# A change to a kernel

A Trainium2 kernel in Tile for eight cores. Each change is traced through the code before it is run; then its result is given, and at the end why.

## The inputs

From the reference program:

~~~python
kernel_name = 'mk_conv_preact_d2_conv_nchw96_a0aab5'
~~~

The reference program's inputs, by name, type and shape, before any split over the cores:

~~~text
x: bfloat16 [8, 96, 256, 256]
L0_conv_qkv_w: bfloat16 [288, 96, 1, 1]
L0_conv_qkv_dw_w: bfloat16 [288, 1, 3, 3]
L0_conv_proj_w: bfloat16 [96, 96, 1, 1]
L1_conv_w1: bfloat16 [24, 96]
L1_conv_gamma: bfloat16 [24]
L1_conv_beta: bfloat16 [24]
L1_conv_running_mean: bfloat16 [24]
L1_conv_running_var: bfloat16 [24]
L1_conv_w2: bfloat16 [864, 24]
L1_conv_b2: bfloat16 [864]
L1_conv_bias: bfloat16 [96]
~~~

## The kernel

This version passes the check below. Lines that stand in the diff are not repeated here, as marked.

~~~python
# ... lines 1 to 3 stand in the diff
from concourse import mybir
from concourse.libnrt import PhysicalAddress, get_dma_mask_from_physical, logical_to_physical_core_id
BF = mybir.dt.bfloat16
F32 = mybir.dt.float32
ALU = mybir.AluOpType
ACT = mybir.ActivationFunctionType
AX = mybir.AxisListType
B, C, H, W = 8, 96, 256, 256
NC = 8
RB = H // NC
PW = 262
XR = RB + 4
BR, BC = 8, 10
IR, IC = BR + 2, BC + 2
NI, NO = IR * IC, BR * BC
NRB, NJ = RB // BR, 26
NT = 2 * NJ
SZ = 240
def input_shard_spec():
    return {}
def kernel(tc, ins, outs):
    nc = tc.nc
# ... lines 26 to 31 stand in the diff
        for j in range(C):
            if i // 3 == j // 3:
                gmat_np[i, j] = 1.0 / (3 * NC)
    sel_np = np.zeros((C, 48), np.float32)
    for i in range(48):
        sel_np[48 + i, i] = 1.0
    hm_np = np.full((48, 48), -30000.0, np.float32)
    for i in range(48):
        for j in range(48):
            if i // 16 == j // 16:
                hm_np[i, j] = 0.0
    delta_np = np.zeros((24, 81), np.float32)
    for t in range(9):
        delta_np[:, t * 9 + t] = 1.0
    sbig_np = np.zeros((9, SZ), np.float32)
    for t in range(9):
        sbig_np[t, 96 + (t // 3) * IC + (t % 3)] = 1.0
    cm_np = np.ones((NO, 1), np.float32)
# ... lines 50 to 55 stand in the diff
    packed = np.zeros((128, 1024), np.float32)
# ... lines 57 to 69 stand in the diff
        tc.sbuf_pool(name="small", bufs=2) as sp,
        tc.psum_pool(name="pbig", bufs=3) as pb,
# ... lines 72 to 86 stand in the diff
            a = sp.tile(shape, F32, name="rq_a", tag=f"rqa{shape[1]}")
            y = sp.tile(shape, F32, name="rq_y", tag=f"rqy{shape[1]}")
            nc.vector.tensor_scalar(out=t[:], in0=v.bitcast(I32), scalar1=1, scalar2=None, op0=ALU.logical_shift_right)
            nc.vector.tensor_scalar(out=y[:].bitcast(I32), in0=t[:], scalar1=-1.0, scalar2=float(0x5F3759DF), op0=ALU.mult, op1=ALU.add)
            for i in range(3):
# ... lines 92 to 97 stand in the diff
        nc.sync.dma_start(out=hmask[:], in_=d_mask[bass.ds(pid, 1), :, :].rearrange("o p f -> (o p) f"))
        ys = [cp.tile([NI, C, NT], BF, name=f"y{i}") for i in range(2)]
        lflat = ys[0][:].rearrange("p c t -> p (c t)")
        lpos = [0]
        def lview(shape):
            n = int(np.prod(shape[1:]))
            v = lflat[: shape[0], lpos[0] : lpos[0] + n]
            lpos[0] += n + n % 2
            return v.rearrange("p (a b) -> p a b", a=shape[1]) if len(shape) == 3 else v
        def k(name, rows=None):
            p0, r, n = cols[name]
            return tb[: (rows or r), p0 : p0 + n]
        identb = cp.tile([128, 128], BF, name="identb")
        nc.vector.tensor_copy(out=identb[:], in_=k("ident"))
        sbig = cp.tile([9, SZ], BF, name="sbig")
        nc.vector.tensor_copy(out=sbig[:], in_=k("sbig"))
        wn = lview([C, 3, C])
        qw = ins["L0_conv_qkv_w"].rearrange("o i a b -> o (i a b)")
        dn = lview([C, 3, 9])
        dw = ins["L0_conv_qkv_dw_w"].rearrange("o i a b -> o (i a b)")
        for src, dst in ((qw, wn), (dw, dn)):
            for g in range(2):
                nc.sync.dma_start(out=dst[0:48, g, :], in_=src[48 * g : 48 * g + 48, :])
                nc.sync.dma_start(out=dst[48:96, g, :], in_=src[96 + 48 * g : 96 + 48 * g + 48, :])
            nc.sync.dma_start(out=dst[:, 2, :], in_=src[192:288, :])
        pn = lview([C, C])
        nc.sync.dma_start(out=pn[:], in_=ins["L0_conv_proj_w"].rearrange("o i a b -> o (i a b)"))
        w1n = lview([24, C])
        nc.sync.dma_start(out=w1n[:], in_=ins["L1_conv_w1"][:, :])
        w2n = lview([C, 9, 24])
        nc.sync.dma_start(out=w2n[:], in_=ins["L1_conv_w2"].rearrange("(c t) j -> c t j", t=9))
        b2n = lview([C, 9])
        nc.sync.dma_start(out=b2n[:], in_=ins["L1_conv_b2"].rearrange("(c t) -> c t", t=9))
        vecs = lview([24, 4])
        for i, n in enumerate(("gamma", "beta", "running_mean", "running_var")):
            nc.sync.dma_start(out=vecs[:, i : i + 1], in_=ins["L1_conv_" + n].rearrange("(p o) -> p o", o=1))
        biasb = lview([C, 1])
        nc.sync.dma_start(out=biasb[:], in_=ins["L1_conv_bias"].rearrange("(p o) -> p o", o=1))
        dvrow = lview([1, C * 9])
        nc.sync.dma_start(out=dvrow[:], in_=dw[192:288, :].flatten().rearrange("(o n) -> o n", o=1))
        bias = cp.tile([C, 1], F32, name="bias")
        nc.vector.tensor_copy(out=bias[:], in_=biasb[:])
        vf = cp.tile([24, 4], F32, name="vf")
        nc.vector.tensor_copy(out=vf[:], in_=vecs[:])
        bna = cp.tile([24, 1], F32, name="bna")
        bnc = cp.tile([24, 1], F32, name="bnc")
        nc.vector.tensor_scalar(out=bnc[:], in0=vf[:, 3:4], scalar1=1e-5, scalar2=None, op0=ALU.add)
        rsqrt(bna[:], bnc[:], [24, 1])
        nc.vector.tensor_tensor(out=bna[:], in0=bna[:], in1=vf[:, 0:1], op=ALU.mult)
        nc.vector.tensor_tensor(out=bnc[:], in0=bna[:], in1=vf[:, 2:3], op=ALU.mult)
        nc.vector.tensor_tensor(out=bnc[:], in0=vf[:, 1:2], in1=bnc[:], op=ALU.subtract)
        def pe_t(dst, src, kk, m):
            pt = ps.tile([128, 512], F32, name="pt", tag="s")
            nc.tensor.matmul(pt[:m, :kk], lhsT=src, rhs=identb[:kk, :kk], start=True, stop=True)
            nc.vector.tensor_copy(out=dst, in_=pt[:m, :kk])
        wT = cp.tile([C, 3, C], BF, name="wT")
        dwT = cp.tile([9, 3, C], BF, name="dwT")
        for g in range(3):
            pe_t(wT[:, g, :], wn[:, g, :], C, C)
            pe_t(dwT[:, g, :], dn[:, g, :], C, 9)
        projT = cp.tile([48, 2, C], BF, name="projT")
        for g in range(2):
# ... lines 160 to 166 stand in the diff
        pe_t(b2T[:], b2n[:], C, 9)
        ones1 = cp.tile([1, 128], BF, name="ones1")
        nc.vector.memset(ones1[:], 1.0)
        dwb = cp.tile([97, 9, C], BF, name="dwb")
        for i in range(2):
            pt = ps.tile([128, 512], F32, name="pt", tag="s")
            nc.tensor.matmul(pt[:97, :432], lhsT=ones1[:, :97], rhs=dvrow[:, 432 * i : 432 * i + 432], start=True, stop=True)
            nc.vector.tensor_copy(out=dwb[:, :, 48 * i : 48 * i + 48].rearrange("p t v -> p v t"),
                                  in_=pt[:97, :432].rearrange("p (v t) -> p v t", t=9))
        def toeplitz(dst, rhs, nch):
            per = 512 // nch
            o = 0
            while o < NO:
                pt = pb.tile([128, 2, 512], F32, name="mm", tag="mm")
                n = min(2 * per, NO - o)
                for i in range(n):
                    r, cc = divmod(o + i, BC)
                    s = 96 - (r * IC + cc)
                    nc.tensor.matmul(pt[:NI, i // per, (i % per) * nch : (i % per + 1) * nch],
                                     lhsT=sbig[:, s : s + NI], rhs=rhs, start=True, stop=True)
                if n == 2 * per:
                    evac(dst[:, :, o : o + n].rearrange("p c (b i) -> p b i c", b=2),
                         pt[:NI, :, : per * nch].rearrange("p b (i c) -> p b i c", c=nch), n * nch)
                else:
                    for b0 in range(0, n, per):
                        m = min(per, n - b0)
                        evac(dst[:, :, o + b0 : o + b0 + m].rearrange("p c i -> p i c"),
                             pt[:NI, b0 // per, : m * nch].rearrange("p (i c) -> p i c", c=nch), m * nch)
                o += n
        T = cp.tile([NI, 3 * C * NO + 48], BF, name="T")
        nc.vector.memset(T[:, 3 * C * NO :], 0.0)
        for g in range(3):
            toeplitz(T[:, g * C * NO : (g + 1) * C * NO].rearrange("p (c o) -> p c o", o=NO), dwT[:, g, :], C)
# ... lines 200 to 224 stand in the diff
            a = cp.tile([48, C], BF, name=f"attn{g}")
            nc.vector.memset(a[:], 0.0)
            Ag.append(a)
        mcol = [cp.tile([C, 97], F32, name=f"mcol{i}") for i in range(2)]
        for m in mcol:
            nc.vector.memset(m[:], 0.0)
        def allgather(dst, src, nm):
            with tc.collective(replica_groups=group, shared_outs=[dst], sems=1, stream=nm) as cc:
# ... lines 233 to 239 stand in the diff
            pt = ps.tile([128, 512], F32, name="pt", tag="s")
            nc.tensor.matmul(pt[:C, 0:2], lhsT=k("gmat"), rhs=s[:, 0:2], start=True, stop=True)
            nc.vector.tensor_copy(out=s[:, 2:4], in_=pt[:C, 0:2])
            nc.vector.tensor_tensor(out=s[:, 5:6], in0=s[:, 2:3], in1=s[:, 2:3], op=ALU.mult)
            nc.vector.tensor_tensor(out=s[:, 5:6], in0=s[:, 3:4], in1=s[:, 5:6], op=ALU.subtract)
# ... lines 245 to 255 stand in the diff
            nc.vector.tensor_copy(out=ms[:, 0:1], in_=mv[:, 0:1])
            nc.vector.tensor_tensor(out=ms[:, 1:2], in0=mv[:, 0:1], in1=mv[:, 0:1], op=ALU.mult)
            nc.vector.tensor_tensor(out=ms[:, 1:2], in0=ms[:, 1:2], in1=mv[:, 1:2], op=ALU.add)
# ... lines 259 to 276 stand in the diff
            wrf = sp.tile([C, 3, C], F32, name="wrf", bufs=1)
            nc.vector.tensor_scalar(out=wrf[:], in0=wT[:], scalar1=s[:, 4:5], scalar2=None, op0=ALU.mult)
            mc = mcol[0]
            nc.vector.tensor_scalar(out=mc[:, 96:97], in0=s[:, 2:3], scalar1=-1.0, scalar2=None, op0=ALU.mult)
            pt = ps.tile([128, 512], F32, name="pt", tag="s")
            nc.tensor.matmul(pt[:97, : 3 * C], lhsT=mc[:], rhs=wrf[:].rearrange("p g c -> p (g c)"), start=True, stop=True)
            wr = sp.tile([97, 3, C], BF, name="wr")
            nc.vector.tensor_copy(out=wr[0:C, :, :], in_=wrf[:])
            nc.vector.tensor_copy(out=wr[96:97, :, :], in_=pt[96:97, : 3 * C].rearrange("p (g c) -> p g c", g=3))
# ... lines 286 to 313 stand in the diff
            zv = z[:, : NT * C].rearrange("p (t c) -> p t c", c=C)
            for c0 in range(0, C, 16):
                pt = pb.tile([128, 2, 512], F32, name="mm", tag="mm")
                for i in range(16):
                    o = base + (c0 + i) * NO
                    nc.tensor.matmul(pt[:, i // 8, (i % 8) * NT : (i % 8 + 1) * NT], lhsT=Tt[:, o : o + 128],
                                     rhs=y[:, c0 + i, :], start=True, stop=True)
                evac(zv[:, :, c0 : c0 + 16].rearrange("p t (b i) -> p b i t", b=2),
                     pt[:NO, :, : 8 * NT].rearrange("p b (i t) -> p b i t", t=NT), 16 * NT)
            return z
        def from_blocks(z, h, put, rls=(0, 1)):
            for rl in rls:
                rb = 2 * h + rl
                for j0, n in ((0, 9), (9, 9), (18, 8)):
                    wd = n * BC
                    pt = pb.tile([128, 2, 1024], BF, name="mmt", tag="mm")
                    pv = pt[:, 0, : BR * wd].rearrange("p (r w) -> p r w", r=BR)
                    for i in range(n):
                        t = rl * NJ + j0 + i
# ... lines 333 to 381 stand in the diff
                nc.tensor.matmul(pt[:C, 0, :512], lhsT=d["wv"][:, t, :],
                                 rhs=xa[:, dy : dy + RB + 2 : RB + 1, dx : dx + W],
# ... lines 384 to 394 stand in the diff
            nc.vector.tensor_reduce(out=g2[:], in_=d["gal"][:].rearrange("p r f -> p f r"), axis=AX.X, op=ALU.add)
            sm = sp.tile([C, 16], F32, name="sm")
            nc.vector.tensor_scalar(out=sm[:, 8:10], in0=g2[:, 48:98:49], scalar1=1e-24, scalar2=None, op0=ALU.max)
            rsqrt(sm[:, 10:12], sm[:, 8:10], [C, 2])
            for g in range(2):
                ri = sm[:, 10 + g : 11 + g]
                gs = sp.tile([C, 48], F32, name="gsc", bufs=1)
                nc.vector.tensor_scalar(out=gs[:], in0=g2[:, 49 * g : 49 * g + 48], scalar1=ri, scalar2=None, op0=ALU.mult)
                pt = ps.tile([128, 512], F32, name="pt", tag="s")
                nc.tensor.matmul(pt[:48, :48], lhsT=gs[:], rhs=k("sel"), start=True, stop=True)
                r4 = sm[0:48, 4 * g + 1 : 4 * g + 2]
                nc.vector.tensor_scalar(out=r4, in0=ri[0:48], scalar1=0.25, scalar2=None, op0=ALU.mult)
                lg = sp.tile([48, 48], F32, name="lg", bufs=1)
                nc.vector.scalar_tensor_tensor(out=lg[:], in0=pt[:48, :48], scalar=r4, in1=k("hm"), op0=ALU.mult, op1=ALU.add)
                mx = sm[0:48, 4 * g + 2 : 4 * g + 3]
                nc.vector.tensor_reduce(out=mx, in_=lg[:], axis=AX.X, op=ALU.max, negate=True)
                su = sm[0:48, 4 * g + 3 : 4 * g + 4]
                nc.scalar.activation(out=lg[:], in_=lg[:], func=ACT.Exp, bias=mx, scale=1.0, accum_out=su)
                nc.vector.reciprocal(out=su, in_=su)
                nc.vector.tensor_scalar(out=Ag[g][:, 48 * g : 48 * g + 48], in0=lg[:], scalar1=su, scalar2=None, op0=ALU.mult)
            pt = ps.tile([128, 512], F32, name="pt", tag="s")
            for g in range(2):
# ... lines 417 to 496 stand in the diff
                    n = 0
                    for r in range(1, NC):
# ... lines 499 to 537 stand in the diff
~~~

## The check

Each version is built for the chip and then run in the instruction-level simulator with its race detector on. The run must end, and the outputs must be finite and agree with the reference within bounds. A version can fail by a data race, a semaphore race, a deadlock, NaN or inf, wrong values, a read of memory that it has not written, or a refusal by the build. The simulator fills memory that was never written with NaN and refuses most reads of bytes that still belong to an earlier tile. Tile gives a tile its slot at its first write; tiles of one tag take their slots in the order in which the code first writes them, while other ready work may be reordered; a deadlock over slots is found when the kernel is built.

## Change 1, to the kernel above

~~~diff
--- before.py
+++ after.py
@@ -1,3 +1,4 @@
+import ml_dtypes
 import numpy as np
 import concourse.bass as bass
 import concourse.tile as tile
@@ -26,6 +27,7 @@
     x, out = ins["x"], outs[0]
     group = [list(range(NC))]
     pid = nc.sync.partition_id()
+    pid_a = nc.scalar.partition_id()
     ident_np = np.eye(128, dtype=np.float32)
     gmat_np = np.zeros((C, C), np.float32)
     for i in range(C):
@@ -50,6 +52,9 @@
     for p in range(NO):
         if p % BC >= 6:
             cm_np[p, 0] = 0.0
+    ctr_np = np.zeros((9, C), np.float32)
+    ctr_np[4, :] = 1.0
+    ones9_np = np.ones((C, 9), np.float32)
     mask_np = np.ones((NC, 128, 2), np.float32)
     mask_np[0, :, 0] = 0.0
     mask_np[7, :, 1] = 0.0
@@ -57,13 +62,19 @@
     cols = {}
     pos = 0
     for name, arr in (("ident", ident_np), ("gmat", gmat_np), ("sel", sel_np), ("hm", hm_np),
-                      ("delta", delta_np), ("sbig", sbig_np), ("cm", cm_np)):
+                      ("delta", delta_np), ("sbig", sbig_np), ("cm", cm_np),
+                      ("ctr", ctr_np), ("ones9", ones9_np)):
         packed[: arr.shape[0], pos : pos + arr.shape[1]] = arr
         cols[name] = (pos, arr.shape[0], arr.shape[1])
         pos += arr.shape[1]
     packed = packed[:, :pos].copy()
     d_packed = nc.inline_tensor(packed, name="k_consts")
     d_mask = nc.inline_tensor(mask_np, name="k_masks")
+    rows_np = np.zeros((NC, XR, PW), np.float32)
+    rows_np[:, :, 1:257] = 1.0
+    rows_np[0, 0:2] = 0.0
+    rows_np[7, XR - 2 :] = 0.0
+    d_rows = nc.inline_tensor(rows_np.reshape(NC, XR * PW).astype(ml_dtypes.bfloat16), name="k_rows")
     stage = [nc.dram_tensor(f"k_stage{b}", [C, H * W], BF) for b in range(B)]
     with (
         tc.sbuf_pool(name="const", bufs=1) as cp,
@@ -72,15 +83,32 @@
         tc.psum_pool(name="psmall", bufs=1) as ps,
     ):
         load = {"v": 0.0, "a": 0.0}
-        def evac(o, i, n, only=None):
-            cv, ca = n / 0.96 + 75, n / 1.2 + 60
-            e = only or ("v" if load["v"] + cv <= load["a"] + ca else "a")
-            if e == "v":
+        bg = []
+        later = []
+        def tick():
+            if bg:
+                bg.pop(0)()
+        def drain_bg():
+            while bg:
+                bg.pop(0)()
+        def flush():
+            while later:
+                later.pop(0)()
+        def evac(o, i, n, add=None, half=False):
+            tick()
+            cv, ca = n / (1.92 if half else 0.96) + 70, n / 1.2 + 55
+            if load["v"] + cv <= load["a"] + ca:
                 load["v"] += cv
-                nc.vector.tensor_copy(out=o, in_=i)
+                if add is None:
+                    nc.vector.tensor_copy(out=o, in_=i)
+                else:
+                    nc.vector.tensor_scalar(out=o, in0=i, scalar1=add, scalar2=None, op0=ALU.add)
             else:
                 load["a"] += ca
-                nc.scalar.copy(out=o, in_=i)
+                if add is None:
+                    nc.scalar.copy(out=o, in_=i)
+                else:
+                    nc.scalar.activation(out=o, in_=i, func=ACT.Identity, bias=add, scale=1.0)
         I32 = mybir.dt.int32
         def rsqrt(dst, v, shape):
             t = sp.tile(shape, I32, name="rq_i", tag=f"rqi{shape[1]}")
@@ -92,6 +120,17 @@
                 nc.vector.tensor_tensor(out=a[:], in0=y[:], in1=y[:], op=ALU.mult)
                 nc.vector.scalar_tensor_tensor(out=a[:], in0=a[:], scalar=-0.5, in1=v, op0=ALU.mult, op1=ALU.mult)
                 nc.vector.scalar_tensor_tensor(out=dst if i == 2 else y[:], in0=a[:], scalar=1.5, in1=y[:], op0=ALU.add, op1=ALU.mult)
+        xas = [cp.tile([97, XR, PW], BF, name=f"xa{i}") for i in range(3)]
+        def x_load(b):
+            xa = xas[b % 3]
+            st[b]["xa"] = xa
+            nc.sync.dma_start(out=xa[0:C, 2 : 2 + RB, 1:257], in_=x[b, :, bass.ds(pid * RB, RB), :])
+            nc.sync.dma_start(out=xa[0:C, 0:2, 1:257], in_=x[b, :, bass.ds((pid * RB + (H - 2)) % H, 2), :])
+            nc.sync.dma_start(out=xa[0:C, XR - 2 : XR, 1:257], in_=x[b, :, bass.ds((pid * RB + RB) % H, 2), :])
+        st = [dict() for _ in range(B)]
+        for i in range(3):
+            nc.scalar.dma_start(out=xas[i][96:97, :, :].rearrange("p r w -> p (r w)"), in_=d_rows[bass.ds(pid_a, 1), :])
+        x_load(0)
         tb = cp.tile([128, pos], F32, name="tb")
         nc.sync.dma_start(out=tb[:], in_=d_packed[:, :])
         hmask = cp.tile([128, 2], F32, name="hmask")
@@ -160,7 +199,7 @@
             pe_t(projT[:, g, :], pn[:, 48 * g : 48 * g + 48], C, 48)
         w1T = cp.tile([C, 24], F32, name="w1T")
         pe_t(w1T[:], w1n[:], 24, C)
-        w2T = cp.tile([24, 9, C], F32, name="w2T")
+        w2T = cp.tile([24, 9, C], BF, name="w2T")
         for t in range(9):
             pe_t(w2T[:, t, :], w2n[:, t, :], C, 24)
         b2T = cp.tile([9, C], F32, name="b2T")
@@ -200,25 +239,15 @@
         T2 = cp.tile([NI, C * NO + 48], BF, name="T2")
         nc.vector.memset(T2[:, C * NO :], 0.0)
         zs = [cp.tile([NO, NT * C + 32], BF, name=f"z{i}") for i in range(2)]
-        xbs = [cp.tile([97, 13 * NI + 8], BF, name=f"xb{i}") for i in range(2)]
+        xbs = [cp.tile([97, NJ * NI + 8], BF, name=f"xb{i}") for i in range(2)]
         for z in zs:
             nc.vector.memset(z[:, NT * C :], 0.0)
         for xb in xbs:
-            nc.vector.memset(xb[:, 13 * NI :], 0.0)
+            nc.vector.memset(xb[:, NJ * NI :], 0.0)
         rot = {"y": 0, "z": 0, "xb": 0}
         def nxt(lst, key):
             rot[key] += 1
             return lst[rot[key] % len(lst)]
-        xas = []
-        for i in range(3):
-            xa = cp.tile([97, XR, PW], BF, name=f"xa{i}")
-            nc.vector.memset(xa[:, :, 0:1], 0.0)
-            nc.vector.memset(xa[:, :, 257:PW], 0.0)
-            nc.vector.memset(xa[96:97, :, 1:257], 1.0)
-            for r0, m in ((0, 0), (XR - 2, 1)):
-                nc.vector.tensor_scalar(out=xa[96:97, r0 : r0 + 2, 1:257], in0=xa[96:97, r0 : r0 + 2, 1:257],
-                                        scalar1=hmask[96:97, m : m + 1], scalar2=None, op0=ALU.mult)
-            xas.append(xa)
         vT = cp.tile([C, RB + 2, W], BF, name="vT")
         Ag = []
         for g in range(2):
@@ -233,7 +262,6 @@
                 (recv,) = cc.sems
                 inc = cc.remote_dma_broadcast_einops(dst, src, remote_sem=recv, repeat="R p f -> S p R f")
                 cc.wait_inc(recv, inc, acquire=[dst])
-        st = [dict() for _ in range(B)]
         def group_stats(all8, tag):
             s = sp.tile([C, 8], F32, name="gs" + tag)
             nc.vector.tensor_reduce(out=s[:, 0:2], in_=all8.rearrange("p r f -> p f r"), axis=AX.X, op=ALU.add)
@@ -245,11 +273,12 @@
             nc.vector.tensor_scalar(out=s[:, 5:6], in0=s[:, 5:6], scalar1=1e-5, scalar2=None, op0=ALU.add)
             rsqrt(s[:, 4:5], s[:, 5:6], [C, 1])
             return s
-        def band_stats(src, tag):
-            bs = sp.tile([C, 16, 6], F32, name="bs" + tag, bufs=1)
-            for i in range(16):
+        def stat_pieces(bs, src):
+            def piece(i):
                 nc.vector.bn_stats(out=bs[:, i, :], in_=src(i))
-            load["v"] += 16 * (512 / 0.96 + 70)
+                load["v"] += 512 / 0.96 + 70
+            return piece
+        def stat_end(bs, tag):
             mv = sp.tile([C, 2], F32, name="mv" + tag)
             ms = sp.tile([C, 2], F32, name="ms" + tag)
             nc.vector.bn_aggr(out=mv[:], in_=bs[:].rearrange("p a b -> p (a b)"))
@@ -259,18 +288,23 @@
             return ms
         def S1(b):
             d = st[b]
-            xa = xas[b % 3]
-            d["xa"] = xa
-            nc.sync.dma_start(out=xa[0:C, 2 : 2 + RB, 1:257], in_=x[b, :, bass.ds(pid * RB, RB), :])
-            nc.sync.dma_start(out=xa[0:C, 0:2, 1:257], in_=x[b, :, bass.ds((pid * RB + (H - 2)) % H, 2), :])
-            nc.sync.dma_start(out=xa[0:C, XR - 2 : XR, 1:257], in_=x[b, :, bass.ds((pid * RB + RB) % H, 2), :])
-            for r0, m in ((0, 0), (XR - 2, 1)):
-                nc.vector.tensor_scalar(out=xa[0:C, r0 : r0 + 2, 1:257], in0=xa[0:C, r0 : r0 + 2, 1:257],
-                                        scalar1=hmask[0:C, m : m + 1], scalar2=None, op0=ALU.mult)
-            ms = band_stats(lambda i: xa[0:C, 2 + 2 * i : 4 + 2 * i, 1:257], "x")
-            al = sp.tile([C, NC, 2], F32, name="alx")
-            allgather(al[:], ms[:], "ag1")
-            d["alx"] = al
+            xa = d["xa"]
+            bs = sp.tile([C, 16, 6], F32, name="bsx", bufs=1)
+            piece = stat_pieces(bs, lambda i: xa[0:C, 2 + 2 * i : 4 + 2 * i, 1:257])
+            def begin():
+                nc.vector.memset(xa[0:C, :, 0:1], 0.0)
+                nc.vector.memset(xa[0:C, :, 257:PW], 0.0)
+                for r0, m in ((0, 0), (XR - 2, 1)):
+                    nc.vector.tensor_scalar(out=xa[0:C, r0 : r0 + 2, 1:257], in0=xa[0:C, r0 : r0 + 2, 1:257],
+                                            scalar1=hmask[0:C, m : m + 1], scalar2=None, op0=ALU.mult)
+            def end():
+                ms = stat_end(bs, "x")
+                al = sp.tile([C, NC, 2], F32, name="alx")
+                d["alx"] = al
+                later.append(lambda: allgather(al[:], ms[:], "ag1"))
+            bg.append(begin)
+            bg.extend([lambda i=i: piece(i) for i in range(16)])
+            bg.append(end)
         def fold(b):
             d = st[b]
             s = group_stats(d["alx"][:], "x")
@@ -286,28 +320,48 @@
             wv = sp.tile([97, 9, C], BF, name="wv", bufs=1)
             nc.vector.tensor_tensor(out=wv[:], in0=dwb[:], in1=wr[:, 2:3, :].to_broadcast([97, 9, C]), op=ALU.mult)
             d["wr"], d["wv"] = wr, wv
-        def xblocks(xa, rb, j0):
+        def xblocks(xa, rb, sub=None):
             xb = nxt(xbs, "xb")
-            w = xa[:, 1 + BR * rb : 1 + BR * rb + IR, BC * j0 : BC * j0 + IC]
-            src = bass.AP(w.tensor, w.offset, [list(w.ap[0]), [BC, 13], [PW, IR], [1, IC]])
-            nc.gpsimd.tensor_copy(out=xb[:, : 13 * NI].rearrange("p (j r c) -> p j r c", r=IR, c=IC), in_=src)
+            p = 97 if sub is None else C
+            w = xa[0:p, 1 + BR * rb : 1 + BR * rb + IR, 0:IC]
+            src = bass.AP(w.tensor, w.offset, [list(w.ap[0]), [BC, NJ], [PW, IR], [1, IC]])
+            dst = xb[0:p, : NJ * NI].rearrange("p (j r c) -> p j r c", r=IR, c=IC)
+            if sub is None:
+                nc.gpsimd.tensor_copy(out=dst, in_=src)
+            else:
+                nc.gpsimd.tensor_scalar(out=dst, in0=src, scalar1=sub, scalar2=None, op0=ALU.subtract)
             return xb
-        def to_blocks(xa, h, rhs):
+        GR = ((0, 10), (10, 10), (20, 6))
+        def to_blocks(xa, h, rhss):
+            yl = [nxt(ys, "y") for _ in rhss]
+            for rl in range(2):
+                xb = xblocks(xa, 2 * h + rl)
+                for i0, n in GR:
+                    t = NJ * rl + i0
+                    for y, rhs in zip(yl, rhss):
+                        pt = pb.tile([128, 2, 512], F32, name="mm", tag="mm")
+                        m = n // 2
+                        for i in range(n):
+                            nc.tensor.matmul(pt[:, i // m, (i % m) * C : (i % m + 1) * C],
+                                             lhsT=xb[:, (i0 + i) * NI : (i0 + i) * NI + 128], rhs=rhs, start=True, stop=True)
+                        evac(y[:, :, t : t + n].rearrange("p c (b i) -> p b i c", b=2),
+                             pt[:NI, :, : m * C].rearrange("p b (i c) -> p b i c", c=C), n * C)
+            flush()
+            return yl
+        def to_blocks_raw(xa, h, mean):
             y = nxt(ys, "y")
-            for ch in range(4):
-                xb = xblocks(xa, 2 * h + ch // 2, 13 * (ch % 2))
-                for i0, n in ((0, 10), (10, 3)):
-                    pt = pb.tile([128, 2, 512], F32, name="mm", tag="mm")
+            for rl in range(2):
+                xb = xblocks(xa, 2 * h + rl, mean)
+                for i0, n in ((0, 20), (20, 6)):
+                    t = NJ * rl + i0
+                    m = n // 2
+                    pt = pb.tile([128, 2, 1024], BF, name="mmt", tag="mm")
                     for i in range(n):
-                        nc.tensor.matmul(pt[:, i // 5, (i % 5) * C : (i % 5 + 1) * C],
-                                         lhsT=xb[:, (i0 + i) * NI : (i0 + i) * NI + 128], rhs=rhs, start=True, stop=True)
-                    t = 13 * ch + i0
-                    if n == 10:
-                        evac(y[:, :, t : t + 10].rearrange("p c (b i) -> p b i c", b=2),
-                             pt[:NI, :, : 5 * C].rearrange("p b (i c) -> p b i c", c=C), n * C)
-                    else:
-                        evac(y[:, :, t : t + n].rearrange("p c i -> p i c"),
-                             pt[:NI, 0, : n * C].rearrange("p (i c) -> p i c", c=C), n * C)
+                        nc.tensor.transpose(pt[:, i // m, (i % m) * C : (i % m + 1) * C],
+                                            xb[0:C, (i0 + i) * NI : (i0 + i) * NI + 128], identb[:C, :C])
+                    evac(y[:, :, t : t + n].rearrange("p c (b i) -> p b i c", b=2),
+                         pt[:NI, :, : m * C].rearrange("p b (i c) -> p b i c", c=C), n * C)
+            flush()
             return y
         def conv_blocks(y, Tt, base):
             z = nxt(zs, "z")
@@ -333,49 +387,50 @@
                         nc.tensor.transpose(pv[:, :, BC * i : BC * (i + 1)], z[:, t * C : t * C + 128], identb[:NO, :NO])
                     wv = min(wd, W - BC * j0)
                     put(rb, BC * j0, wv, pv[:C, :, :wv])
-        def S2qk(b):
+        def gram(gsb, g, h, z):
+            zv = z[:, : NT * C].rearrange("p (t c) -> p t c", c=C)
+            nc.vector.tensor_scalar(out=zv[:, NJ - 1 : NT : NJ, :], in0=zv[:, NJ - 1 : NT : NJ, :],
+                                    scalar1=k("cm"), scalar2=None, op0=ALU.mult)
+            pg = ps.tile([128, 512], F32, name="pg", tag="g")
+            for t in range(NT):
+                nc.tensor.matmul(pg[:, :C], lhsT=z[:, t * C : t * C + 128], rhs=z[:, t * C : t * C + C],
+                                 start=(t == 0), stop=(t == NT - 1))
+                if t % 16 == 15:
+                    tick()
+            o = gsb[:, g * C : (g + 1) * C]
+            if h == 0:
+                nc.vector.tensor_copy(out=o, in_=pg[:C, :C])
+            else:
+                nc.vector.tensor_tensor(out=o, in0=pg[:C, :C], in1=o, op=ALU.add)
+        def S2(b, hook):
             d = st[b]
             xa = d["xa"]
-            fold(b)
+            wr = d["wr"]
             gsb = sp.tile([C, 2 * C], F32, name="gsb", bufs=1)
-            def gram(g, h, z):
-                zv = z[:, : NT * C].rearrange("p (t c) -> p t c", c=C)
-                nc.vector.tensor_scalar(out=zv[:, NJ - 1 : NT : NJ, :], in0=zv[:, NJ - 1 : NT : NJ, :],
-                                        scalar1=k("cm"), scalar2=None, op0=ALU.mult)
-                pg = ps.tile([128, 512], F32, name="pg", tag="g")
-                for t in range(NT):
-                    nc.tensor.matmul(pg[:, :C], lhsT=z[:, t * C : t * C + 128], rhs=z[:, t * C : t * C + C],
-                                     start=(t == 0), stop=(t == NT - 1))
-                o = gsb[:, g * C : (g + 1) * C]
-                if h == 0:
-                    nc.vector.tensor_copy(out=o, in_=pg[:C, :C])
-                else:
-                    nc.vector.tensor_tensor(out=o, in0=pg[:C, :C], in1=o, op=ALU.add)
-            units = [(g, h) for h in range(2) for g in range(2)]
-            ya, za = {}, {}
-            for i in range(len(units) + 2):
-                if i < len(units):
-                    g, h = units[i]
-                    ya[i] = to_blocks(xa, h, d["wr"][:, g, :])
-                if 1 <= i <= len(units):
-                    g, h = units[i - 1]
-                    za[i - 1] = conv_blocks(ya[i - 1], T, g * C * NO)
-                if i >= 2:
-                    g, h = units[i - 2]
-                    gram(g, h, za[i - 2])
-            gp = sp.tile([C, 2, 49], F32, name="gp")
+            qk = [wr[:, 0, :], wr[:, 1, :]]
+            y = to_blocks(xa, 0, qk)
+            za = [conv_blocks(y[g], T, g * C * NO) for g in range(2)]
+            y = to_blocks(xa, 1, qk)
+            for g in range(2):
+                gram(gsb, g, 0, za[g])
+            za = [conv_blocks(y[g], T, g * C * NO) for g in range(2)]
+            yv = to_blocks(xa, 0, [wr[:, 2, :]])
+            for g in range(2):
+                gram(gsb, g, 1, za[g])
+            gp = sp.tile([C, 2, 49], F32, name="gp", bufs=1)
             gv = gsb[:].rearrange("p (g c) -> p g c", g=2)
             nc.vector.tensor_copy(out=gp[:, :, 0:48], in_=gv[:, :, 0:48])
             for g in range(2):
                 nc.vector.tensor_tensor(out=gv[:, g, :], in0=gv[:, g, :], in1=k("ident", C)[:, :C], op=ALU.mult)
             nc.vector.tensor_reduce(out=gp[:, :, 48:49], in_=gv, axis=AX.X, op=ALU.add)
             gal = sp.tile([C, NC, 98], F32, name="gal", bufs=1)
-            allgather(gal[:], gp[:].rearrange("p g c -> p (g c)"), "ag2")
             d["gal"] = gal
-        def S2v(b):
-            d = st[b]
-            xa = d["xa"]
-            ya = [to_blocks(xa, h, d["wr"][:, 2, :]) for h in range(2)]
+            later.append(lambda: allgather(gal[:], gp[:].rearrange("p g c -> p (g c)"), "ag2"))
+            yv += to_blocks(xa, 1, [wr[:, 2, :]])
+            drain_bg()
+            za = [conv_blocks(yv[0], T, 2 * C * NO)]
+            hook()
+            za.append(conv_blocks(yv[1], T, 2 * C * NO))
             pt = pb.tile([128, 2, 512], F32, name="mm", tag="mm")
             for t in range(9):
                 dy, dx = divmod(t, 3)
@@ -384,11 +439,10 @@
                                  start=(t == 0), stop=(t == 8))
             evac(vT[:, 0 : RB + 2 : RB + 1, :], pt[:C, 0, :512].rearrange("p (a w) -> p a w", a=2), 512)
             def put(rb, c0, n, src):
-                evac(vT[:, 1 + BR * rb : 1 + BR * rb + BR, c0 : c0 + n], src, n * BR)
-            za = [conv_blocks(ya[h], T, 2 * C * NO) for h in range(2)]
+                evac(vT[:, 1 + BR * rb : 1 + BR * rb + BR, c0 : c0 + n], src, n * BR, half=True)
             for h in range(2):
                 from_blocks(za[h], h, put)
-        def S3(b):
+        def S3a(b):
             d = st[b]
             xa = d["xa"]
             g2 = sp.tile([C, 98], F32, name="g2", bufs=1)
@@ -417,80 +471,112 @@
                 nc.tensor.matmul(pt[:C, :C], lhsT=Ag[g][:], rhs=projT[:, g, :], start=(g == 0), stop=(g == 1))
             pT = sp.tile([C, C], BF, name="pT")
             nc.vector.tensor_copy(out=pT[:], in_=pt[:C, :C])
+            d["pT"] = pT
+        def S3b(b):
+            d = st[b]
+            xa, pT = d["xa"], d["pT"]
             vf_ = vT[:].rearrange("p r w -> p (r w)")
             rows = RB + 2
-            for r0 in range(0, rows, 2):
+            bs = sp.tile([C, 16, 6], F32, name="bsy", bufs=1)
+            piece = stat_pieces(bs, lambda i: xa[0:C, 2 + 2 * i : 4 + 2 * i, 1:257])
+            def unit(r0):
                 pt = pb.tile([128, 2, 512], F32, name="mm", tag="mm")
                 nc.tensor.matmul(pt[:C, 0, :512], lhsT=pT[:], rhs=vf_[:, r0 * W : (r0 + 2) * W], start=True, stop=True)
-                for i in range(2):
-                    rr = r0 + i
-                    if rr == 0 or rr == rows - 1:
-                        sc = hmask[0:C, 0:1] if rr == 0 else hmask[0:C, 1:2]
-                        nc.vector.scalar_tensor_tensor(out=xa[0:C, 1 + rr, 1:257], in0=pt[:C, 0, i * W : (i + 1) * W], scalar=sc,
-                                                       in1=xa[0:C, 1 + rr, 1:257], op0=ALU.mult, op1=ALU.add)
-                    elif r0 == 0 or r0 == rows - 2:
-                        nc.vector.tensor_tensor(out=xa[0:C, 1 + rr, 1:257], in0=pt[:C, 0, i * W : (i + 1) * W],
-                                                in1=xa[0:C, 1 + rr, 1:257], op=ALU.add)
-                    elif i == 0:
-                        nc.vector.tensor_tensor(out=xa[0:C, 1 + rr : 3 + rr, 1:257],
-                                                in0=pt[:C, 0, :512].rearrange("p (a w) -> p a w", a=2),
-                                                in1=xa[0:C, 1 + rr : 3 + rr, 1:257], op=ALU.add)
-            load["v"] += 17 * (512 / 0.96 + 75)
-            ms = band_stats(lambda i: xa[0:C, 2 + 2 * i : 4 + 2 * i, 1:257], "y")
-            al = sp.tile([C, NC, 2], F32, name="aly")
-            allgather(al[:], ms[:], "ag3")
-            d["aly"] = al
-        def S4(b):
+                load["v"] += 512 / 0.96 + 75
+                if 0 < r0 < rows - 2:
+                    nc.vector.tensor_tensor(out=xa[0:C, 1 + r0 : 3 + r0, 1:257],
+                                            in0=pt[:C, 0, :512].rearrange("p (a w) -> p a w", a=2),
+                                            in1=xa[0:C, 1 + r0 : 3 + r0, 1:257], op=ALU.add)
+                else:
+                    for i in range(2):
+                        rr = r0 + i
+                        o = xa[0:C, 1 + rr, 1:257]
+                        p_ = pt[:C, 0, i * W : (i + 1) * W]
+                        if rr in (0, rows - 1):
+                            sc = hmask[0:C, 0:1] if rr == 0 else hmask[0:C, 1:2]
+                            nc.vector.scalar_tensor_tensor(out=o, in0=p_, scalar=sc, in1=o, op0=ALU.mult, op1=ALU.add)
+                        else:
+                            nc.vector.tensor_tensor(out=o, in0=p_, in1=o, op=ALU.add)
+                if r0 >= 2:
+                    piece(r0 // 2 - 1)
+            def end():
+                ms = stat_end(bs, "y")
+                al = sp.tile([C, NC, 2], F32, name="aly")
+                d["aly"] = al
+                later.append(lambda: allgather(al[:], ms[:], "ag3"))
+            bg.extend([lambda r0=r0: unit(r0) for r0 in range(0, rows, 2)])
+            bg.append(end)
+        def S4w(b):
             d = st[b]
             xa = d["xa"]
             s = group_stats(d["aly"][:], "y")
-            dg = sp.tile([C, C], F32, name="dg", bufs=1)
-            nc.vector.tensor_scalar(out=dg[:], in0=k("ident", C)[:, :C], scalar1=s[:, 4:5], scalar2=None, op0=ALU.mult)
-            mc = mcol[1]
-            nc.vector.tensor_scalar(out=mc[:, 96:97], in0=s[:, 2:3], scalar1=-1.0, scalar2=None, op0=ALU.mult)
-            pt = ps.tile([128, 512], F32, name="pt", tag="s")
-            nc.tensor.matmul(pt[:97, :C], lhsT=mc[:], rhs=dg[:], start=True, stop=True)
-            nw = sp.tile([97, C], BF, name="nw")
-            nc.vector.tensor_copy(out=nw[0:C, :], in_=dg[:])
-            nc.vector.tensor_copy(out=nw[96:97, :], in_=pt[96:97, :C])
-            ya = [to_blocks(xa, h, nw[:]) for h in range(2)]
+            d["s"] = s
+            mean, rs = s[:, 2:3], s[:, 4:5]
             pooled = sp.tile([C, 1], F32, name="pooled")
-            nc.vector.tensor_scalar(out=pooled[:], in0=s[:, 0:1], scalar1=1.0 / NC, scalar2=s[:, 2:3], op0=ALU.mult, op1=ALU.subtract)
-            nc.vector.tensor_tensor(out=pooled[:], in0=pooled[:], in1=s[:, 4:5], op=ALU.mult)
+            nc.vector.tensor_scalar(out=pooled[:], in0=s[:, 0:1], scalar1=1.0 / NC, scalar2=mean, op0=ALU.mult, op1=ALU.subtract)
+            nc.vector.tensor_tensor(out=pooled[:], in0=pooled[:], in1=rs, op=ALU.mult)
             pt = ps.tile([128, 512], F32, name="pt", tag="s")
             nc.tensor.matmul(pt[:24, 0:1], lhsT=w1T[:], rhs=pooled[:], start=True, stop=True)
             h1 = sp.tile([24, 1], F32, name="h1")
             nc.vector.tensor_scalar(out=h1[:], in0=pt[:24, 0:1], scalar1=bna[:], scalar2=bnc[:], op0=ALU.mult, op1=ALU.add)
             nc.vector.tensor_scalar(out=h1[:], in0=h1[:], scalar1=-1.0, scalar2=80.0, op0=ALU.mult, op1=ALU.min)
             nc.scalar.activation(out=h1[:], in_=h1[:], func=ACT.Exp)
+            pm = sp.tile([C, 2], F32, name="pm")
+            nc.vector.tensor_scalar(out=pm[:], in0=hmask[0:C, :], scalar1=-1.0, scalar2=1.0, op0=ALU.mult, op1=ALU.add)
+            nc.vector.tensor_scalar(out=pm[:], in0=pm[:], scalar1=mean, scalar2=None, op0=ALU.mult)
+            for i, r in ((0, 1), (1, XR - 2)):
+                nc.vector.tensor_scalar(out=xa[0:C, r, 1:257], in0=xa[0:C, r, 1:257], scalar1=pm[:, i : i + 1], scalar2=None, op0=ALU.add)
+            nc.vector.tensor_scalar(out=xa[0:C, :, 0:1], in0=xa[0:C, :, 0:1], scalar1=0.0, scalar2=mean, op0=ALU.mult, op1=ALU.add)
+            nc.vector.tensor_scalar(out=xa[0:C, :, 257:PW], in0=xa[0:C, :, 257:PW], scalar1=0.0, scalar2=mean, op0=ALU.mult, op1=ALU.add)
+            cst = sp.tile([C, 1], F32, name="cst")
+            nc.vector.tensor_tensor(out=cst[:], in0=mean, in1=bias[:], op=ALU.add)
+            d["cst"] = cst
+            dg = sp.tile([C, C], F32, name="dg", bufs=1)
+            nc.vector.tensor_scalar(out=dg[:], in0=k("ident", C)[:, :C], scalar1=rs, scalar2=None, op0=ALU.mult)
             nc.vector.tensor_scalar(out=h1[:], in0=h1[:], scalar1=1.0, scalar2=None, op0=ALU.add)
             nc.vector.reciprocal(out=h1[:], in_=h1[:])
-            hd = sp.tile([24, 9, 9], F32, name="hd", bufs=1)
-            nc.vector.tensor_scalar(out=hd[:].rearrange("p a b -> p (a b)"), in0=k("delta"), scalar1=h1[:], scalar2=None, op0=ALU.mult)
+            hd = sp.tile([24, 2, 81], BF, name="hd", bufs=1)
+            nc.vector.tensor_scalar(out=hd[:, 0, :], in0=k("delta"), scalar1=h1[:], scalar2=None, op0=ALU.mult)
+            nc.vector.scalar_tensor_tensor(out=hd[:, 1, :], in0=k("delta"), scalar=h1[:], in1=hd[:, 0, :], op0=ALU.mult, op1=ALU.subtract)
+            pr = ps.tile([128, 512], F32, name="pg", tag="g")
+            nc.tensor.matmul(pr[:9, :C], lhsT=k("ones9"), rhs=dg[:], start=True, stop=True)
+            rrow = sp.tile([9, C], F32, name="rrow", bufs=1)
+            nc.vector.tensor_copy(out=rrow[:], in_=pr[:9, :C])
             pt = ps.tile([128, 512], F32, name="pt", tag="s")
-            for t in range(9):
-                nc.tensor.matmul(pt[:9, :C], lhsT=hd[:, t, :], rhs=w2T[:, t, :], start=(t == 0), stop=(t == 8))
-            d2 = sp.tile([9, C], BF, name="d2")
-            nc.vector.tensor_tensor(out=d2[:], in0=pt[:9, :C], in1=b2T[:], op=ALU.add)
+            for i in range(18):
+                t = i // 2
+                nc.tensor.matmul(pt[:9, :C], lhsT=hd[:, i % 2, 9 * t : 9 * t + 9], rhs=w2T[:, t, :], start=(i == 0), stop=(i == 17))
+            df = sp.tile([9, C], F32, name="df", bufs=1)
+            nc.vector.tensor_tensor(out=df[:], in0=pt[:9, :C], in1=b2T[:], op=ALU.add)
+            nc.vector.tensor_tensor(out=df[:], in0=df[:], in1=rrow[:], op=ALU.mult)
+            d2 = sp.tile([9, C], BF, name="d2", bufs=1)
+            nc.vector.tensor_tensor(out=d2[:], in0=df[:], in1=k("ctr"), op=ALU.add)
             toeplitz(T2[:, : C * NO].rearrange("p (c o) -> p c o", o=NO), d2[:], C)
+        def image(xa):
+            return xa[0:C].rearrange("p r w -> p (r w)")[:, : RB * W].rearrange("p (r w) -> p r w", w=W)
+        def S4(b, hook):
+            d = st[b]
+            xa = d["xa"]
+            cst = d["cst"]
+            oi = image(xa)
+            ya = [to_blocks_raw(xa, h, d["s"][:, 2:3]) for h in range(2)]
             za = [conv_blocks(ya[h], T2, 0) for h in range(2)]
-            for h in range(2):
-                for rl in range(2):
-                    q = 2 * h + rl
-                    o = sp.tile([C, BR, W], BF, name="o", bufs=1)
-                    def put(rb, c0, n, src, o=o):
-                        nc.vector.scalar_tensor_tensor(
-                            out=o[:, :, c0 : c0 + n], in0=src, scalar=bias[:],
-                            in1=xa[0:C, 2 + BR * rb : 2 + BR * rb + BR, 1 + c0 : 1 + c0 + n], op0=ALU.add, op1=ALU.add)
-                        load["v"] += n * BR / 0.96 + 75
-                    from_blocks(za[h], h, put, (rl,))
-                    send(b, q, o)
+            def put(rb, c0, n, src):
+                evac(oi[:, BR * rb : BR * rb + BR, c0 : c0 + n], src, n * BR, add=cst[:], half=True)
+            from_blocks(za[0], 0, put)
+            hook()
+            from_blocks(za[1], 1, put)
+            drain_bg()
+            flush()
+            send(b)
         pend = []
-        HB = BR * W
-        def collect(last=False):
+        BW = RB * W
+        def phys(logical):
+            return int(logical_to_physical_core_id(logical))
+        def collect():
             if not pend:
                 return
-            b, half, cc = pend.pop()
+            b, cc = pend.pop()
             (recv,) = cc.sems
             for arm in tc.SwitchCoreId([mybir.EngineType.Pool], n=128):
                 if arm.logical % NC == 0:
@@ -499,39 +585,52 @@
                         src = arm.logical - arm.logical % NC + r
                         n += bin(get_dma_mask_from_physical(phys(src), arm.pa.phys)).count("1")
                     cc.wait_inc(recv, n, acquire=[stage[b][:, :]])
-                    ov = out[b].rearrange("c (r h) w -> c r (h w)", r=NC)[:, 1:, half * HB : (half + 1) * HB]
-                    sv = stage[b].rearrange("c (r n) -> c r n", r=NC)[:, 1:, half * HB : (half + 1) * HB]
-                    nc.gpsimd.dma_start(out=ov, in_=sv)
-        def phys(logical):
-            v = logical_to_physical_core_id(logical)
-            return v if isinstance(v, int) else int(v)
-        def send(b, half, o):
+                    nc.gpsimd.dma_start(out=out[b].rearrange("c h w -> c (h w)")[:, BW:], in_=stage[b][:, BW:])
+        def send(b):
+            xi = image(st[b]["xa"]).rearrange("p r w -> p (r w)")
             collect()
-            with tc.collective(replica_groups=group, shared_outs=[stage[b][:, :]], sems=1, stream="send", alternate_barrier_sems=True) as cc:
+            with tc.collective(replica_groups=group, shared_outs=[stage[b][:, :]], sems=1, stream="send",
+                               alternate_barrier_sems=True) as cc:
                 (recv,) = cc.sems
                 for arm in tc.SwitchCoreId([mybir.EngineType.Pool], n=128):
                     r = arm.logical % NC
                     if r == 0:
                         cc.wait_entry_barrier(synchronizes=[stage[b][:, :]])
-                        nc.gpsimd.dma_start(out=out[b, :, half * BR : (half + 1) * BR, :], in_=o[:])
+                        nc.gpsimd.dma_start(out=out[b, :, 0:RB, :], in_=image(st[b]["xa"]))
                     else:
                         p = phys(arm.logical - r)
                         pa = PhysicalAddress.from_phys(p, node_id=arm.node_id_4)
-                        off = r * RB * W + half * HB
-                        cc.remote_dma(stage[b][:, off : off + HB], o[:].rearrange("p r w -> p (r w)"), remote_sem=recv,
-                                      pid=pa.pnc, routing_id=pa.rid,
+                        cc.remote_dma(stage[b][:, r * BW : (r + 1) * BW], xi, remote_sem=recv, pid=pa.pnc, routing_id=pa.rid,
                                       dma_engine_mask=get_dma_mask_from_physical(arm.pa.phys, p))
-            pend.append((b, half, cc))
+            pend.append((b, cc))
         S1(0)
-        for i in range(B + 2):
-            if i >= 2:
-                S4(i - 2)
+        drain_bg()
+        flush()
+        fold(0)
+        for i in range(B + 1):
+            if i + 1 < B:
+                x_load(i + 1)
+            if i >= 1:
+                S3b(i - 1)
+            if i < B:
+                S2(i, (lambda: S4w(i - 1)) if i else (lambda: None))
+            else:
+                drain_bg()
+                flush()
+                S4w(i - 1)
             if i + 1 < B:
                 S1(i + 1)
-            if i < B:
-                S2qk(i)
-            if 1 <= i <= B:
-                S3(i - 1)
-            if i < B:
-                S2v(i)
+            def pre():
+                if i + 1 < B:
+                    drain_bg()
+                    flush()
+                    fold(i + 1)
+                if i < B:
+                    S3a(i)
+            if i >= 1:
+                S4(i - 1, pre)
+            else:
+                drain_bg()
+                flush()
+                pre()
         collect()
~~~

### Trace

1. Hunks in order.
- Imports `ml_dtypes`; adds `pid_a` on the scalar queue.
- Packs `ctr` [9,96] and `ones9` [96,9] into `tb`; adds DRAM constant `d_rows` [8, 9432] bf16.
- `evac` gains `tick()`, `add`, `half`; lists `bg` and `later` appear.
- `xas` move forward; row 96 now comes by DMA; `x_load(0)` moves forward.
- `w2T` becomes bf16; `xbs` grow to 26·120+8; the old `xas` memsets go.
- Statistics are split into pieces; `S1` defers its work and its allgather.
- `xblocks` takes 26 blocks, optionally subtracting a mean; `to_blocks` serves several `rhs`; `to_blocks_raw` transposes into tag `mm`.
- `S2qk`/`S2v` merge into `S2`; `S3` splits; `S4w` builds a filter with the residual in it; `S4` writes over `xa`.
- `send` runs once per batch; the main loop is rewritten.

2. SBUF growth near the limit? Const, padded to 32 bytes: xa 3·18880=56640, tb 747·4→3008, hmask 32, ys 19968, identb+sbig 736, four small tiles 128, wT+dwT+projT+w1T 1632, w2T+b2T+ones1+dwb 4096, T 46176, T2 15456, zs 20096, xbs 2·6272=12544, vT 17408, attn 384, mcol 832. Sum: 199136.
Small: rsqrt tags 384, gs 128, bs 768, mv/ms 256, al 256, wrf 1152, wr 1152, wv 1728, gsb 768, gp 416, gal 3136, g2 416, sm 128, gsc+lg 384, pT 384, pooled/h1/pm/cst 256, dg 384, hd 352, rrow+df 768, d2 192. Sum: 13408.
Total 212544. The Trainium skill's SBUF page gives about 208 KiB usable. It fits by about 300 bytes; removing `o` (4096) and shrinking `w2T` pay for `xbs`.

3. PSUM: `pb` 3×2 banks plus tags `s` and `g` are 8 banks. `[128, 2, 1024]` bf16 is two banks; ten transposes of 96 fill 960 of 1024 elements in one bank. `pr` reuses tag `g`, whose earlier `pg` tiles are evacuated in `gram`.

4. Who writes `xa` before the first read? Row 96 is written whole, pads included, by `nc.scalar.dma_start(out=xas[i][96:97...`. Rows 0..95 take columns 1:257 from `x_load` (rows 0:2, 2:34, 34:36); `begin` zeroes columns 0 and 257:262 and applies `hmask`. `S1(0)`, `drain_bg()`, `flush()`, `fold(0)` all precede `S2(0)`. `st` is defined before `x_load(0)` is called. No NaN source here.

5. Block extents. `xblocks` reaches column 25·10+11=261, inside 262, and for rb=3 rows 25..34, inside 36. The last `lhsT` ends at 25·120+128=3128, exactly the width of `xb`; its 8-column tail is memset. With `sub`, only partitions 0:96 are written and the transpose reads `xb[0:C, ...]`. The GpSimd `tensor_scalar` has SBUF operands only.

6. Could `tick()` inside `evac` deadlock tag `mm`? The outer `pt` is held after its matmuls, then `unit` allocates a second `mm` tile, writes it and evacuates it before the outer copy is emitted. The unit's release does not depend on the outer copy, and three slots exist. In `gram` a `tick()` call stands between accumulating matmuls; `bg` is empty by then, and a unit's `start=True` would be in another bank, so bits of `pg` stay. Closed.

7. Is `aly` gathered before `S4w`? The suspicion: `drain_bg()` in `S2` has no `flush()` after it before `hook()`. At i=1, bg holds 17 units + `end` = 18. First `to_blocks` with two rhs: 2·3·2=12 evacs; two `conv_blocks`: 12 more, total 24. `end` therefore runs in the second conv, and the next `to_blocks(xa, 1, qk)` ends in `flush()`. i=7 is the same; at i=8 the else branch drains and flushes. bg is empty at each start because `S4` ends with `drain_bg()`; at i=0 the else branch drains.

8. `alx` and `gal`: `S1(i+1)` is queued after `S2(i)`; `pre` does `drain_bg()`, `flush()`, then `fold(i+1)`. `ag2` joins `later` before `yv += to_blocks(...)`, which flushes; `S3a(i)` reads `gal` afterwards. `i` in the lambdas is used within its own iteration. `wv` with one buffer: `fold(i+1)` follows all matmuls of `S2(i)`.

9. `vT` overlap: `S3b(i-1)` units read the old `vT`; `drain_bg()` stands before the edge-row `evac(vT...)` and `put`. Units r0=2..32 call `piece` 0..15; piece 15 reads rows 32,33, written by units 30 and 32, both earlier. Correct.

10. `ys`/`zs` rotation. Two y tiles feed two convs before `to_blocks(xa, 1, qk)` rewrites them; `gram` for h=0 is emitted before `za` is recomputed. The two `yv` tiles are consumed by convs with `hook()` between, and `S4w` touches neither list. `T2`'s rebuild follows the convs of `S4(i-2)`.

11. Mathematics of `S4w`. d2 = (filter+b2)·rs + centre 1; the input is xa−mean; `cst`=mean+bias. The sum gives conv of the normalised input + xa + bias. Padding must become zero after subtraction: pad columns are set to `mean`, and rows 1 and 34 get (1−mask)·mean, being zero there on the edge cores. bf16 rounding of the mean leaves a small residue; rounding 1+… in `d2` costs at most about 0.4 per cent. `hd` keeps a high and a low bf16 part. `rrow[t,c]` = Σ ones·dg = rs[c]. The 18 matmuls pair `hd[:, i % 2, 9t:9t+9]` with `w2T[:, t, :]`, both bf16.

12. `image(xa)` aliases input bytes. Both `to_blocks_raw` calls precede the first `put`, and no later line reads that batch's old `xa`; Tile orders the write after the GpSimd reads. Partition 96 is outside it. `x_load(i+1)` refills the tile of batch i−2, sent in iteration i−1; the read by `remote_dma` precedes it in program order, and pads are memset again by `begin`. Stage offsets r·8192 match `out[...][:, BW:]`; one remote DMA per source matches the count formula in `collect`. `collect()` still precedes each new send.

13. Operand legality. `Identity` with a [96,1] fp32 bias reading bf16 PSUM: the PSUM page allows reads at element alignment in any dtype. Vector writes of narrow types go to SBUF. Two-SBUF-input vector instructions start at partition 0 in both. Transposes have even runs from aligned starts: 96 in `to_blocks_raw`, `BC` = 10 in `from_blocks`.

14. Forecast. No certain fault was found. The riskiest access is the read of `aly` in `S4w`, closed by 24 ticks against 18 entries followed by `flush()` in `to_blocks`. Residual risks are the SBUF margin of about 300 bytes, the numerical bound on the bf16 filter, and the remote read of `xa` ahead of its reload.

Verdict before the run: it passes the check (chance of passing: 77 in 100).

### Result

The version passed the check.

## Why change 1 passed

A near version read memory that it had not written, or went out of bounds:

~~~text
concourse.bass_interp.WorkerFailure: Worker process crashed during simulation: 1 (exit code 1), 2 (exit code 1), 3 (exit code 1), 4 (exit code 1), 5 (exit code 1), 6 (exit code 1), 7 (exit code 1), 8 (exit code 1)
Worker 1 raised RuntimeError: Attempt to read data for psum tensor mm_672 (id: 52) accessed memory that's potentially conflicting with
- mm_636 (line 342, id: 49)
(The other workers' errors are in this exception's `raised`, and on stderr.)
~~~

From that version to this one:

~~~diff
--- before.py
+++ after.py
@@ -341,13 +341,10 @@
                     for y, rhs in zip(yl, rhss):
                         pt = pb.tile([128, 2, 512], F32, name="mm", tag="mm")
+                        m = n // 2
                         for i in range(n):
-                            nc.tensor.matmul(pt[:, i // 5, (i % 5) * C : (i % 5 + 1) * C],
+                            nc.tensor.matmul(pt[:, i // m, (i % m) * C : (i % m + 1) * C],
                                              lhsT=xb[:, (i0 + i) * NI : (i0 + i) * NI + 128], rhs=rhs, start=True, stop=True)
-                        if n == 10:
-                            evac(y[:, :, t : t + 10].rearrange("p c (b i) -> p b i c", b=2),
-                                 pt[:NI, :, : 5 * C].rearrange("p b (i c) -> p b i c", c=C), n * C)
-                        else:
-                            evac(y[:, :, t : t + 6].rearrange("p c (b i) -> p b i c", b=2),
-                                 pt[:NI, :, : 3 * C].rearrange("p b (i c) -> p b i c", c=C), n * C)
+                        evac(y[:, :, t : t + n].rearrange("p c (b i) -> p b i c", b=2),
+                             pt[:NI, :, : m * C].rearrange("p b (i c) -> p b i c", c=C), n * C)
             flush()
             return yl
~~~

The easiest place to break is the six-block group of `GR = ((0, 10), (10, 10), (20, 6))`. One evacuation reads both PSUM banks as `pt[:NI, :, : m * C]`, so the matmuls must put the same number of blocks in each bank. `m = n // 2` sets both the write index `pt[:, i // m, ...]` and the read width: 5 and 5 blocks for n = 10, 3 and 3 for n = 6. Every column read (480 or 288 per bank) has been written in that tile.

The near version wrote with `i // 5` but read `: 3 * C` of both banks for n = 6. Blocks 0 to 4 went to bank 0 and only block 5 to bank 1, columns 0:96. The copy still read columns 0:288 of bank 1, so 192 columns were never written in that tile; bank 0's columns 288:480 were written and not read. Its message, a read of `mm_672` conflicting with `mm_636`, fits: those bytes still belonged to an earlier tile of tag `mm`. The message gives no shape, but the differing lines change only the n = 6 group's result, and the version with them changed passed, so the refused read is that group's.

The deciding rule, that most reads of bytes still owned by an earlier tile are refused, this copy's among them, comes from the stated check and the message.

The trace in hindsight. No step decided this point. Step 3 counted "ten transposes of 96" for the raw path but never split the fp32 group of six between its banks, and step 7 used the groups only to count evacuations. The pass was forecast without closing this risk.

Step 7 is false in "`end` therefore runs in the second conv": 12 evacuations in `to_blocks` plus 6 in the first `conv_blocks` make 18, so `end` runs at the first conv's last evacuation. Its ordering before the flush still holds.

Step 2 is also false in "removing `o` (4096) and shrinking `w2T` pay for `xbs`": they free 4096 + 1728 = 5824 bytes, while the two `xb` tiles grow by 6272. Its total of 212544 bytes does not rest on that remark.

The pass settles that the tiles of step 2 fit and, for the simulator, that the bf16 filter of step 11 stays within the check's bounds and that the reload of step 12 raises no race. It does not settle the last two on the chip.

To carry over. When one strided copy replaces separate evacuations of a partly filled PSUM tile, run the smallest group by hand and check that the matmul index fills exactly the columns the copy reads in each bank.
